# A change to a kernel

A Trainium2 kernel in raw Bass. Each change is traced through the code before it is run; then its result is given, and at the end why.

## The inputs

From the reference program:

~~~python
kernel_name = 'mk_adj_ffn_d1_adj_r2_e4d03a'
~~~

The reference program's inputs, by name, type and shape:

~~~text
x: float32 [16, 512, 256]
adj: float32 [16, 512, 512]
L0_gnn_W1: float32 [512, 256]
L0_gnn_b1: float32 [512]
L0_gnn_gamma: float32 [512]
L0_gnn_beta: float32 [512]
L0_gnn_W2: float32 [256, 512]
L0_gnn_b2: float32 [256]
L0_ffn_weight: float32 [256, 256]
~~~

## The kernel

This version passes the check below. Parts that the changes do not touch are left out, as marked.

~~~python
import concourse.bass as bass
from concourse import mybir
from concourse.alu_op_type import AluOpType as ALU
from contextlib import ExitStack
def adjacency_gnn_then_fp8_ffn(nc, x, adj, W1, b1, gamma, beta, W2, b2, ffn_w, out):
    FP32, FP16, BF16, U32 = mybir.dt.float32, mybir.dt.float16, mybir.dt.bfloat16, mybir.dt.uint32
    ACT = mybir.ActivationFunctionType
    AX = mybir.AxisListType
    PART = 128
    G, C, D = x.shape
    F = W1.shape[0]
    TILES, DT, FT = C // PART, D // PART, F // PART
    assert (TILES, DT, FT) == (4, 2, 4) and G >= 16 and W2.shape == (D, F) and ffn_w.shape == (D, D)
    PAIRS = TILES // 2
    SLOTS = 3
# ... lines 16 to 28 left out
    ROUND_SCALE = float(2 ** 20 - 1)
    ROUND_UP = float(2 ** 20)
# ... lines 31 to 37 stand in the diff
    out_dram = out.rearrange("g (p k) d -> g p k d", k=TILES)
    edge_w_dram = adj[:, 0, :]
    with ExitStack() as ctx:
        def sb(name, shape, dt):
# ... lines 42 to 48 stand in the diff
            for s in shape:
                size *= s
            at, taken[0] = taken[0], taken[0] + size
            part = rows[:, at:at + size]
            return part if len(shape) == 1 else part.rearrange("p (a b) -> p a b", b=shape[1])
        x1 = sb("x1", [PART, G, TILES, D], FP32)
        v = sb("v", [PART, G, TILES, D], FP32)
        w1_hi = sb("w1_hi", [PART, DT, F], FP16)
        w1_lo = sb("w1_lo", [PART, DT, F], FP16)
        w2_hi = sb("w2_hi", [PART, FT, D], FP16)
        w2_lo = sb("w2_lo", [PART, FT, D], FP16)
        wq = sb("wq", [PART, DT, D], BF16)
        b1_all = sb("b1_all", [PART, F], FP32)
# ... lines 62 to 68 stand in the diff
        u_hi = sb("u_hi", [PART, TILES, U_STRIDE], FP16)
        u_lo = sb("u_lo", [PART, TILES, D], FP16)
        m_hi = sb("m_hi", [PART, TILES, D], FP16)
        m_lo = sb("m_lo", [PART, TILES, D], FP16)
        z_hi = sb("z_hi", [PART, DT, C], FP16)
        z_lo = sb("z_lo", [PART, DT, C], FP16)
        h = sb("h", [PART, TILES, F], FP32)
        r_parts = sb("r_parts", [PART, 2, TILES, F], FP16)
        r_hi, r_lo = r_parts[:, 0, :, :], r_parts[:, 1, :, :]
        rT_hi = sb("rT_hi", [PART, TILES, FT, PART], FP16)
        rT_lo = sb("rT_lo", [PART, TILES, FT, PART], FP16)
# ... lines 80 to 82 left out
        xw_hi, xw_lo = ([rT_lo[:, 2 * q + part, :, :].rearrange("p k c -> p (k c)") for q in range(PAIRS)] for part in range(2))
        minus_half, minus_one = small(TILES), small(TILES)
# ... lines 85 to 90 stand in the diff
        row_bound, h_scale, scale_sq, eps_row = small(TILES), small(TILES), small(TILES), small(TILES)
        h_sum, h_neg_mean, h_sq, h_var, h_rstd = small(TILES), small(TILES), small(TILES), small(TILES), small(TILES)
        v_six, v_mv = small(TILES, 6), small(TILES, 2)
        v_var, v_rstd, v_neg_mean, v_shift = small(TILES), small(TILES), small(TILES), small(TILES)
        v_amax, extremes = small(G), small(2, TILES)
        w_amax, w_amax_all, w_safe, w_pow2, w_inv, w_mul = small(4), small(4), small(4), small(4), small(4), small(4)
        dinv_mul, bias_mul, bias_col, bias_floor = small(2), small(1), small(DT), small(2)
        w2_sum, w2_neg_mean = small(DT), small(DT)
        ffn_scale = small(12)
        early_v = v[:, G - 8:G - 2, :, :].rearrange("p g k d -> p (g k d)")
# ... lines 101 to 109 stand in the diff
        w2b = early_x[:, 3072:4096].rearrange("p (k f) -> p k f", k=DT)
        squares_first = [w2b[:, k // 2, (F // 2) * (k % 2):(F // 2) * (k % 2 + 1)].bitcast(BF16) for k in range(TILES)]
        q_abs = [h[:, p, :].bitcast(BF16) for p in range(2)]
        q_sum = [r_parts[:, p, :, :].rearrange("p a b -> p (a b)").bitcast(FP32) for p in range(2)]
        q_rounder = [H[p][:, 0:2, :].rearrange("p a b -> p (a b)").bitcast(BF16) for p in range(2)]
        qT = [HT[p][:, 0:2, :, :].rearrange("p a b c -> p a (b c)").bitcast(BF16) for p in range(2)]
        psum = ctx.enter_context(nc.psum_tensor("banks", [PART, 8, 512], FP32))
        bank = [psum[:, i, :] for i in range(8)]
# ... lines 118 to 122 left out
        def p_bank(n, j):
            return bank[roles(n)[0][j]]
        def d_bank(n):
            return bank[roles(n)[1]]
        def z_bank(n, k):
            return bank[roles(n)[2][k]]
        def xw_bank(n, q):
            p, d, z, w = roles(n)
            return bank[(w, p[0])[q]]
        def a_bank(n, t):
            p, d, z, w = roles(n)
            return bank[(p[1], p[2], p[3], z[0])[t]]
        def p2_bank(n, j):
            p, d, z, w = roles(n)
            return bank[(z[1], w, p[0] if n < G else z[0], d)[j]]
# ... lines 138 to 144 stand in the diff
        ffn_amax_early_bank = d_bank(2)[:, PART:2 * PART]
        vT_banks = [psum[:, 4 + 2 * p:6 + 2 * p, :] for p in range(2)]
        y_banks = [psum[:, 2 * p:2 * p + 2, :] for p in range(2)]
        ffn_amax_bank = bank[0]
        x_in = [sem(f"x_in{i}") for i in range(4)]
        adj_fetched = sem("adj_fetched")
# ... lines 151 to 161 stand in the diff
        amax_rows, amax_T, w2_amax_rows, w2_amax_T, scales_done, bias_floor_done = (
            sem("amax_rows"), sem("amax_T"), sem("w2_amax_rows"), sem("w2_amax_T"), sem("scales_done"), sem("bias_floor_done"))
        ffn_amax_row, base_second = sem("ffn_amax_row"), sem("base_second")
        w2_T, w2T_copied, w2_hi_done, w2_done, beta_w2_done = (
            sem("w2_T"), sem("w2T_copied"), sem("w2_hi_done"), sem("w2_done"), sem("beta_w2_done"))
        x_six_done, x_moments, x_var_done, x_rstd_done = sem("x_six_done"), sem("x_moments"), sem("x_var_done"), sem("x_rstd_done")
        u_done, u_hi_done, u_lo_done, base_half, base_done = (
            sem("u_done"), sem("u_hi_done"), sem("u_lo_done"), sem("base_half"), sem("base_done"))
# ... lines 170 to 176 stand in the diff
        xw_psum, xw_done, xw_hi_done, xw_lo_done = sem("xw_psum"), sem("xw_done"), sem("xw_hi_done"), sem("xw_lo_done")
        a_psum, a_done, relu_done, r_hi_done, r_lo_done = (
            sem("a_psum"), sem("a_done"), sem("relu_done"), sem("r_hi_done"), sem("r_lo_done"))
        mean_done, sq_done, h_var_done, h_rstd_done = sem("mean_done"), sem("sq_done"), sem("h_var_done"), sem("h_rstd_done")
        p2_psum, m2_hi_done, m2_lo_done = sem("p2_psum"), sem("m2_hi_done"), sem("m2_lo_done")
        o_psum, x1_done = sem("o_psum"), sem("x1_done")
        v_six_done, v_moments, v_var_done, v_rstd_done, v_shift_done, v_done, v_amax_done = (
            sem("v_six_done"), sem("v_moments"), sem("v_var_done"), sem("v_rstd_done"), sem("v_shift_done"), sem("v_done"), sem("v_amax_done"))
        extremes_done = sem("extremes_done")
        row_amax_done, row_amax_T, ffn_scales_done = sem("row_amax_done"), sem("row_amax_T"), sem("ffn_scales_done")
        vT_psum, q_abs_done, q_rounder_done, q_sum_done, q_low_done, q_high_done = (
            sem("vT_psum"), sem("q_abs_done"), sem("q_rounder_done"), sem("q_sum_done"), sem("q_low_done"), sem("q_high_done"))
        y_psum, y_done, x1_stored, out_added, out_done, out_stored = (
            sem("y_psum"), sem("y_done"), sem("x1_stored"), sem("out_added"), sem("out_done"), sem("out_stored"))
        block = ctx.enter_context(nc.Block())
        def wait(eng, semaphore, count):
            if count > 0:
                eng.wait_ge(semaphore, count)
        def live(g):
            return 0 <= g < G
        def u_of(g):
            return v[:, g, :, :] if g < 2 else u[:, :, :]
        @block.sync
        def _(sp):
            def fetch_x(g):
                wait(sp, x_in[g % 4], 16 * (g // 4))
                sp.dma_start(x1[:, g, :, :], x_dram[g]).then_inc(x_in[g % 4], 16)
# ... lines 204 to 209 stand in the diff
                sp.dma_start_transpose(HT[g % SLOTS][:, :, :, :].rearrange("p a b c -> p (a b) c"),
                                       H[g % SLOTS][:, :, :].rearrange("p a b -> p (a b)")).then_inc(HT_in[g % SLOTS], 16)
            def transpose_r_hi(g, t):
                sp.wait_ge(r_hi_done, TILES * g + t + 1)
                if t % 2 == 0:
                    wait(sp, xw_lo_done, PAIRS * (g - 1) + t // 2 + 1)
                sp.dma_start_transpose(rT_hi[:, t, :, :], r_hi[:, t, :]).then_inc(rT_hi_in[t], 16)
            def transpose_r_lo(g, t):
                sp.wait_ge(r_lo_done, TILES * g + t + 1)
                if t == 0:
                    wait(sp, p2_psum, TILES * g)
                sp.dma_start_transpose(rT_lo[:, t, :, :], r_lo[:, t, :]).then_inc(rT_lo_in[t], 16)
            def store_x1(g):
                sp.wait_ge(x1_done, TILES * (g + 1))
                sp.dma_start(out_dram[g], x1[:, g, :, :]).then_inc(x1_stored, 16)
            fetch_x(0)
            fetch_adj(0)
# ... lines 227 to 237 stand in the diff
            def transpose_r(g, t):
                transpose_r_hi(g, t)
                transpose_r_lo(g, t)
            def step(n):
                if live(n + 1):
# ... lines 243 to 248 stand in the diff
                if live(n + 3):
                    fetch_x(n + 3)
# ... lines 251 to 263 left out
            for g in range(ADDED, G):
                sp.wait_ge(out_done, g - ADDED + 1)
                sp.dma_start(out_dram[g], x1[:, g, :, :]).then_inc(out_stored, 16)
            sp.wait_ge(x1_stored, 16 * ADDED)
            sp.wait_ge(out_stored, 16 * (G - ADDED))
        @block.gpsimd
        def _(pool):
            nc.gpsimd.memset(ident[:, :], 0.0).then_inc(ident_zero, 1)
            pool.wait_ge(ident_zero, 1)
            nc.gpsimd.affine_select(out=ident[:, :], in_=ident[:, :], compare_op=ALU.not_equal, fill=1.0, base=0,
# ... lines 274 to 277 left out
            nc.gpsimd.memset(eps_f[:, :], EPS * F).then_inc(consts_done, 1)
            nc.gpsimd.memset(u_hi[:, :, D:U_STRIDE], 1.0).then_inc(consts_done, 1)
# ... lines 280 to 288 stand in the diff
                nc.gpsimd.tensor_tensor(u_lo[:, :, :], u_of(g), u_hi[:, :, 0:D], ALU.subtract).then_inc(u_lo_done, 1)
            def base_first_half(g):
                if g == 0:
                    pool.wait_ge(b2_in, 16)
                nc.gpsimd.tensor_tensor(u_of(g), u_of(g), b2_all[:, :].unsqueeze(1).to_broadcast([PART, TILES, D]), ALU.add).then_inc(base_half, 1)
            def base_second_half(g):
                pool.wait_ge(base_half, max(g, 1))
                nc.gpsimd.tensor_tensor(x1[:, g, :, :], x1[:, g, :, :], u_of(g), ALU.add).then_inc(base_done, 1)
# ... lines 297 to 299 left out
            def row_scale(g):
                pool.wait_ge(dinv1_done, g + 1)
                if g == 0:
                    pool.wait_ge(bias_floor_done, 1)
                nc.gpsimd.tensor_scalar(row_bound[:, :], dinv1[:, :], ROW_BOUND, bias_floor[:, 1:2], ALU.mult, ALU.max).then_inc(row_bound_done, 1)
# ... lines 305 to 311 left out
            def h_inverse_std(g):
                pool.wait_ge(sq_done, TILES * (g + 1))
                pool.wait_ge(eps_row_done, g + 1)
                nc.gpsimd.tensor_tensor(h_var[:, :], h_sq[:, :], eps_row[:, :], ALU.add).then_inc(h_var_done, 1)
                pool.wait_ge(h_var_done, g + 1)
                nc.gpsimd.tensor_tensor(h_rstd[:, :], h_var[:, :], minus_half[:, :], ALU.pow).then_inc(h_rstd_done, 1)
            def v_inverse_std(g):
                pool.wait_ge(v_moments, g + 1)
                nc.gpsimd.tensor_tensor(v_var[:, :], v_mv[:, :, 1], eps_col[:, :], ALU.add).then_inc(v_var_done, 1)
                nc.gpsimd.tensor_scalar(v_neg_mean[:, :], v_mv[:, :, 0], -1.0, 0.0, ALU.mult, ALU.add).then_inc(v_var_done, 1)
# ... lines 322 to 324 left out
                nc.gpsimd.tensor_tensor(v_shift[:, :], v_neg_mean[:, :], v_rstd[:, :], ALU.mult).then_inc(v_shift_done, 1)
            def xw_low(g, q):
                pool.wait_ge(xw_hi_done, PAIRS * g + q + 1)
                nc.gpsimd.tensor_tensor(xw_lo[q], xw[q], xw_hi[q], ALU.subtract).then_inc(xw_lo_done, 1)
# ... lines 329 to 345 stand in the diff
            nc.gpsimd.tensor_tensor(w2g, w2_raw, gamma_row.unsqueeze(1).to_broadcast([PART, DT, F]), ALU.mult).then_inc(w2g_done, 1)
            pool.wait_ge(beta_in, 16)
            nc.gpsimd.tensor_tensor(w2b, w2_raw, beta_row.unsqueeze(1).to_broadcast([PART, DT, F]), ALU.mult).then_inc(w2b_done, 1)
            def step(n):
# ... lines 350 to 358 left out
                    row_eps(n)
                if n == 1:
# ... lines 361 to 377 stand in the diff
                    pool.wait_ge(w2_done, 1)
                    base_second_half(0)
# ... lines 380 to 383 left out
            for n in range(G + 1):
                if live(n):
                    pool.wait_ge(q_sum_done, n + 1)
                    wait(pool, y_psum, n - 1)
                    if n < ADDED + 2:
                        pool.wait_ge(q_rounder_done, n + 2)
                    nc.gpsimd.tensor_tensor(qT[n % 2][:, 0, :], q_sum[n % 2][:, 0:C], q_rounder[n % 2][:, 0:C], ALU.subtract).then_inc(q_low_done, 1)
                if ADDED + 2 <= n < G:
                    nc.gpsimd.tensor_tensor(qT[n % 2][:, 1, :], q_sum[n % 2][:, C:2 * C], q_rounder[n % 2][:, C:2 * C], ALU.subtract).then_inc(q_high_done, 1)
                if 0 <= n - 3 < ADDED:
                    pool.wait_ge(y_done, n - 2)
                    nc.gpsimd.dma_start(out_dram[n - 3], x1[:, n - 3, :, :], accum_op=ALU.add).then_inc(out_added, 16)
# ... lines 396 to 405 stand in the diff
                nc.scalar.activation(u_hi[:, :, 0:D], u_of(g), ACT.Copy).then_inc(u_hi_done, 1)
            def m_high(n, j):
                act.wait_ge(binv64_done, TILES * n + j + 1)
                nc.scalar.activation(m_hi[:, j, :], p_bank(n, j)[:, 0:D], ACT.Copy, scale=binv64[:, j:j + 1]).then_inc(m_hi_done, 1)
            def square(g, t):
                act.wait_ge(mean_done, g + 1)
                nc.scalar.activation(squares_first[t] if g == 0 else squares[t], h[:, t, :], ACT.Square, bias=h_neg_mean[:, t:t + 1],
                                     accum_out=h_sq[:, t:t + 1]).then_inc(sq_done, 1)
            def z_high(n, k):
                act.wait_ge(z_psum, DT * n + k + 1)
                nc.scalar.activation(z_hi[:, k, :], z_bank(n, k)[:, :], ACT.Copy, scale=Z_DOWN).then_inc(z_hi_done, 1)
            def normalise_v(g, t):
                act.wait_ge(v_shift_done, g + 1)
                nc.scalar.activation(v[:, g, t, :], x1[:, g, t, :], ACT.Identity,
                                     bias=v_shift[:, t:t + 1], scale=v_rstd[:, t:t + 1]).then_inc(v_done, 1)
            def xw_high(g, q):
                act.wait_ge(xw_done, TILES * g + 2 * q + 2)
                nc.scalar.activation(xw_hi[q], xw[q], ACT.Copy).then_inc(xw_hi_done, 1)
            def relu(n, t):
                act.wait_ge(h_scale_done, n + 1)
                act.wait_ge(a_done, TILES * n + t + 1)
                nc.scalar.activation(h[:, t, :], h[:, t, :], ACT.Relu, scale=h_scale[:, t:t + 1],
                                     accum_out=h_sum[:, t:t + 1]).then_inc(relu_done, 1)
            def r_high(n, t):
                act.wait_ge(relu_done, TILES * n + t + 1)
                nc.scalar.activation(r_hi[:, t, :], h[:, t, :], ACT.Copy).then_inc(r_hi_done, 1)
            def m2_high(n, j):
                act.wait_ge(p2_psum, TILES * (n - 1) + j + 1)
                nc.scalar.activation(m_hi[:, j, :], p2_bank(n, j)[:, 0:D], ACT.Copy, scale=binv[(n - 1) % 2][:, j:j + 1]).then_inc(m2_hi_done, 1)
# ... lines 435 to 447 stand in the diff
                nc.scalar.activation(w1_hi[:, k, :], w1T_banks[k], ACT.Copy, scale=w_mul[:, 0:1]).then_inc(w1_hi_done, 1)
            def sum_w2(o):
                act.wait_ge(w2g_done, 1)
                nc.scalar.activation(w2g[:, o, :], w2g[:, o, :], ACT.Copy, accum_out=w2_sum[:, o:o + 1]).then_inc(w2_sum_done, 1)
            def centre_w2():
                act.wait_ge(w2_sum_done, DT)
                nc.scalar.activation(w2_neg_mean[:, :], w2_sum[:, :], ACT.Copy, scale=-1.0 / F).then_inc(w2_mean_done, 1)
                act.wait_ge(w2_mean_done, 1)
                for o in range(DT):
                    nc.scalar.activation(w2g[:, o, :], w2g[:, o, :], ACT.Identity, bias=w2_neg_mean[:, o:o + 1]).then_inc(w2c_done, 1)
            def bias_through_w2(o):
                act.wait_ge(w2b_done, 1)
                nc.scalar.activation(w2b[:, o, :], w2b[:, o, :], ACT.Copy, accum_out=bias_col[:, o:o + 1]).then_inc(bias_col_done, 1)
            def evict_w2():
                for q in range(PAIRS):
                    act.wait_ge(w2_T, q + 1)
                    nc.scalar.activation(w2T_raw[:, 2 * q:2 * q + 2, :].rearrange("p k d -> p (k d)"), w2T_banks[q], ACT.Copy).then_inc(w2T_copied, 1)
            def split_w2():
# ... lines 466 to 472 stand in the diff
                for j in range(TILES):
                    m_high(0, j)
                split_w1(1)
                z_high(0, 0)
                z_high(0, 1)
                sum_w2(0)
# ... lines 479 to 484 stand in the diff
                bias_through_w2(1)
                relu(0, 1)
# ... lines 487 to 504 left out
            def step(n):
# ... lines 506 to 514 left out
                    square(n - 1, 2)
                    square(n - 1, 3)
# ... lines 517 to 522 stand in the diff
                    normalise_v(n - 2, 0)
                    normalise_v(n - 2, 1)
# ... lines 525 to 529 left out
                if live(n - 1):
                    xw_high(n - 1, 1)
# ... lines 532 to 539 stand in the diff
                if n == G - 1:
                    relu(n, 2)
# ... lines 542 to 569 left out
            def ffn_abs(n):
                act.wait_ge(vT_psum, n + 1)
                wait(act, q_rounder_done, n - 1)
                nc.scalar.activation(q_abs[n % 2], vT_banks[n % 2].rearrange("p k c -> p (k c)"), ACT.Abs,
                                     scale=ffn_scale[:, 8:9]).then_inc(q_abs_done, 1)
            def ffn_out(n):
# ... lines 576 to 578 left out
                nc.scalar.activation(x1[:, n, :, :].rearrange("p k d -> p (k d)"), y_banks[n % 2].rearrange("p b c -> p (b c)"), ACT.Copy,
                                     scale=ffn_scale[:, 7:8]).then_inc(y_done, 1)
# ... lines 581 to 586 left out
        def _(dve):
            chain = [0]
            def link(ins):
# ... lines 590 to 597 stand in the diff
                nc.vector.tensor_tensor(x1[:, 1, :, :], x1[:, 1, :, :], u_of(1), ALU.add).then_inc(base_second, 1)
            def x_stats(g, t):
                if t == 0:
                    dve.wait_ge(x_in[g % 4], 16 * (g // 4 + 1))
                    nc.vector.memset(dve_gate[:, 0:1], 0.0)
# ... lines 603 to 608 stand in the diff
                ins.then_inc(x_moments, 1)
            def x_statistics(g):
# ... lines 611 to 623 stand in the diff
                nc.vector.tensor_scalar(H[g % SLOTS][:, :, :], adj_in, 0.0, None, ALU.not_equal).then_inc(H_done, 1)
            def invert_count(n, j):
                dve.wait_ge(p_psum, TILES * n + j + 1)
                nc.vector.tensor_scalar(count64[:, j:j + 1], p_bank(n, j)[:, D:D + 1], 1.0, 1.0 / M_SCALE, ALU.max, ALU.mult).then_inc(count_done, 1)
                dve.wait_ge(count_done, TILES * n + j + 1)
                nc.vector.reciprocal(binv64[:, j:j + 1], count64[:, j:j + 1]).then_inc(binv64_done, 1)
            def m_low(n, j):
                dve.wait_ge(m_hi_done, TILES * n + j + 1)
                nc.vector.scalar_tensor_tensor(m_lo[:, j, :], p_bank(n, j)[:, 0:D], binv64[:, j:j + 1], m_hi[:, j, :],
                                               ALU.mult, ALU.subtract).then_inc(m_lo_done, 1)
            def keep_binv(n):
# ... lines 635 to 645 stand in the diff
                nc.vector.reciprocal(deg_inv[:, :], deg_safe[:, :]).then_inc(deg_steps, 1)
                dve.wait_ge(deg_steps, 4 * n + 3)
                now = dinv_first[:, :] if n == 0 else dinv
                nc.vector.scalar_tensor_tensor(now, deg, 0.0, deg_inv[:, :], ALU.is_gt, ALU.mult).then_inc(deg_steps, 1)
                dve.wait_ge(deg_steps, 4 * n + 4)
                if n > 0:
                    nc.vector.tensor_scalar(dinv2[n % 2][:, :], now, dinv_mul[:, 1:2], None, ALU.mult).then_inc(dinv2_done, 1)
                nc.vector.tensor_scalar(dinv1[:, :], now, dinv_mul[:, 0:1], None, ALU.mult).then_inc(dinv1_done, 1)
            def v_stats(g, t):
                if g == G - 1:
                    dve.wait_ge(x1_done, TILES * g + t + 1)
                    nc.vector.memset(dve_gate[:, 2:3], 0.0)
                elif t == 0:
                    dve.wait_ge(x1_done, TILES * (g + 1))
                    nc.vector.memset(dve_gate[:, 2:3], 0.0)
                nc.vector.bn_stats(v_six[:, t, :], x1[:, g, t, :]).then_inc(v_six_done, 1)
            def v_aggregate(g):
                dve.wait_ge(v_six_done, TILES * (g + 1))
                nc.vector.memset(dve_gate[:, 3:4], 0.0)
                for t in range(TILES):
                    ins = nc.vector.bn_aggr(v_mv[:, t, :], v_six[:, t, :])
# ... lines 667 to 754 left out
            def finish_w2():
                dve.wait_ge(w2_hi_done, 1)
                nc.vector.scalar_tensor_tensor(w2_lo[:, :, :], w2T_raw, w_mul[:, 1:2], w2_hi[:, :, :],
                                               ALU.mult, ALU.subtract).then_inc(w2_done, 1)
            def round_ffn_weight(part):
                if part == 0:
                    link(nc.vector.tensor_scalar(w_safe[:, 3:4], w_amax_all[:, 3:4], AMAX_FLOOR, None, ALU.max))
                    link(nc.vector.reciprocal(w_inv[:, 3:4], w_safe[:, 3:4]))
                    link(nc.vector.tensor_scalar(w_mul[:, 3:4], w_inv[:, 3:4], FP8_MAX, None, ALU.mult))
                    link(nc.vector.reciprocal(ffn_scale[:, 6:7], w_mul[:, 3:4]))
                if part == 1:
                    link(nc.vector.tensor_scalar(wq_in, ffn_raw, w_mul[:, 3:4], None, ALU.mult))
                if part == 2:
                    link(nc.vector.scalar_tensor_tensor(wq_rounder, wq_in, -1.0, wq_in, ALU.mult, ALU.max))
                if part == 3:
                    link(nc.vector.tensor_scalar(wq_rounder, wq_rounder, ROUND_FLOOR, ROUND_SCALE, ALU.max, ALU.mult))
                if part == 4:
                    link(nc.vector.tensor_tensor(wq_sum, wq_in, wq_rounder, ALU.add))
# ... lines 773 to 784 stand in the diff
                m_low(0, 0)
                invert_count(0, 2)
# ... lines 787 to 793 left out
                z_low(0, 0)
                x_stats(1, 3)
# ... lines 796 to 804 stand in the diff
                w2_magnitude()
                make_h(0, 2)
                w2_and_bias_magnitude()
                make_h(0, 3)
            def step(n):
# ... lines 810 to 812 left out
                if live(n):
# ... lines 814 to 821 left out
                    m_low(n, 2)
                    m_low(n, 3)
# ... lines 824 to 829 stand in the diff
                    v_stats(n - 2, 0)
                    v_stats(n - 2, 1)
# ... lines 832 to 854 left out
                if n == G:
                    xw_low_last(n - 1, 1)
# ... lines 857 to 866 stand in the diff
                        m2_low(n, j)
                    if n > 0 and live(n + 2):
# ... lines 869 to 923 left out
        def _(pe):
            def on_all_partitions(dst, column):
                return nc.tensor.transpose(dst, column.to_broadcast([PART, PART]), ident[:, :])
            def edge_sums(n, j, parts, last=True):
                mask, dst = H[n % SLOTS], p_bank(n, j)
                for k in range(TILES):
                    for part in parts:
# ... lines 931 to 933 left out
                        ins = nc.tensor.matmul(dst[:, 0:cols], mask[:, k, PART * j:PART * (j + 1)], moving,
                                               start=(k == 0 and not low), stop=(k == TILES - 1 and low))
                if last:
                    ins.then_inc(p_psum, 1)
            def transpose_w1():
                pe.wait_ge(w1_in, 16)
                for k in range(DT):
                    for f in range(FT):
                        ins = nc.tensor.transpose(w1T_banks[k][:, PART * f:PART * (f + 1)], w1_raw[:, f, PART * k:PART * (k + 1)], ident[:, :])
# ... lines 943 to 949 stand in the diff
                pe.wait_ge(consts_done, 5)
                pe.wait_ge(H_done, 1)
# ... lines 952 to 954 left out
                    if j == 0:
                        first_maxima()
# ... lines 957 to 980 stand in the diff
                    if d == 0:
                        pe.wait_ge(m_lo_done, TILES * n + k + 1)
                    nc.tensor.matmul(z_bank(n, d)[:, :], m_hi[:, k, PART * d:PART * (d + 1)], HT[n % SLOTS][:, :, k, :], start=(k == 0), stop=False)
                    ins = nc.tensor.matmul(z_bank(n, d)[:, :], m_lo[:, k, PART * d:PART * (d + 1)], HT[n % SLOTS][:, :, k, :],
                                           start=False, stop=(k == TILES - 1))
                ins.then_inc(z_psum, 1)
            def through_w2(n, q):
                g = n - 1
                wait(pe, x1_done, TILES * (n - 1))
# ... lines 990 to 992 left out
                for tt in range(2):
# ... lines 994 to 997 left out
                    for k in range(FT):
                        nc.tensor.matmul(dst, rT_hi[:, t, k, :], w2_hi[:, k, :], start=(k == 0), stop=False)
                        nc.tensor.matmul(dst, rT_hi[:, t, k, :], w2_lo[:, k, :], start=False, stop=False)
                        ins = nc.tensor.matmul(dst, rT_lo[:, t, k, :], w2_hi[:, k, :], start=False, stop=(k == FT - 1))
                ins.then_inc(xw_psum, 1)
            def through_w1(n, t):
                for k in range(DT):
# ... lines 1005 to 1007 left out
                    ins = nc.tensor.matmul(a_bank(n, t)[:, :], lo, w1_hi[:, k, :], start=False, stop=(k == DT - 1))
                ins.then_inc(a_psum, 1)
            def edge_sums2(n, j):
                mask = H[(n - 1) % SLOTS]
                for k in range(TILES):
# ... lines 1013 to 1015 left out
                    ins = nc.tensor.matmul(p2_bank(n, j)[:, 0:D], mask[:, k, PART * j:PART * (j + 1)], lo,
                                           start=False, stop=(k == TILES - 1))
                ins.then_inc(p2_psum, 1)
            def last_edge_sums2():
                mask = H[(G - 1) % SLOTS]
                for q in range(PAIRS):
                    pe.wait_ge(xw_lo_done, PAIRS * (G - 1) + q + 1)
                    for j in range(TILES):
                        for kk in range(2):
# ... lines 1025 to 1028 left out
                            ins = nc.tensor.matmul(p2_bank(G, j)[:, 0:D], stationary, lo, start=False, stop=last)
                        if q == PAIRS - 1:
                            ins.then_inc(p2_psum, 1)
            def last_outputs():
                for q in range(PAIRS):
                    for t in range(TILES):
                        for k in (2 * q, 2 * q + 1):
# ... lines 1036 to 1039 left out
                            ins = nc.tensor.matmul(o_bank(G, t)[:, 0:D], stationary, m_lo[:, k, :], start=False, stop=(k == TILES - 1))
                        if q == PAIRS - 1:
                            ins.then_inc(o_psum, 1)
            def outputs(n):
                for k in range(TILES):
                    pe.wait_ge(m2_lo_done, TILES * (n - 1) + k + 1)
                    for t in range(TILES):
# ... lines 1047 to 1050 left out
                        ins = nc.tensor.matmul(o_bank(n, t)[:, 0:D], stationary, m_lo[:, k, :], start=False, stop=(k == TILES - 1))
                        if k == TILES - 1:
                            ins.then_inc(o_psum, 1)
            def transpose_w2():
                pe.wait_ge(w2c_done, DT)
                pe.wait_ge(dinv1_done, 1)
                for q in range(PAIRS):
                    for kk in range(2):
                        for o in range(DT):
                            f = 2 * q + kk
                            ins = nc.tensor.transpose(w2T_banks[q][:, D * kk + PART * o:D * kk + PART * (o + 1)],
                                                      w2g[:, o, PART * f:PART * (f + 1)], ident[:, :])
                    ins.then_inc(w2_T, 1)
            def spread_w2_maxima():
                pe.wait_ge(a_done, TILES)
                pe.wait_ge(w2_amax_rows, 1)
                on_all_partitions(w2_amax_bank, w_amax[:, 1:2])
                for o in range(DT):
                    ins = nc.tensor.matmul(bias_bank[:, PART * o:PART * (o + 1)], bias_col[:, o:o + 1].to_broadcast([PART, PART]),
# ... lines 1070 to 1079 stand in the diff
                elif live(n):
                    pe.wait_ge(H_done, n + 1)
                    pe.wait_ge(u_lo_done, n + 1)
                    for j in range(TILES):
                        if n == 1 and j >= 2:
                            pe.wait_ge(w2T_copied, j - 1)
# ... lines 1086 to 1098 stand in the diff
                if live(n):
                    if n == 0:
                        pe.wait_ge(w1_done, DT)
# ... lines 1102 to 1109 left out
                elif live(n - 1):
                    pe.wait_ge(dinv1_done, n + 1)
# ... lines 1112 to 1116 left out
            def transpose_v(g):
# ... lines 1118 to 1120 left out
                for k in range(DT):
                    for t in range(TILES):
                        ins = nc.tensor.transpose(vT_banks[g % 2][:, k, PART * t:PART * (t + 1)], v[:, g, t, PART * k:PART * (k + 1)], ident[:, :])
                ins.then_inc(vT_psum, 1)
            def product(g):
# ... lines 1126 to 1129 left out
                for t in range(TILES):
                    for k in range(DT):
                        ins = nc.tensor.matmul(y_banks[g % 2][:, t // 2, D * (t % 2):D * (t % 2 + 1)], qT[g % 2][:, k, PART * t:PART * (t + 1)], wq[:, k, :],
# ... lines 1133 to 1162 left out
~~~

## The check

Each version is built for the chip and then run in the instruction-level simulator with its race detector on. The run must end, and the outputs must be finite and agree with the reference within bounds. A version can fail by a data race, a semaphore race, a deadlock, NaN or inf, wrong values, a read of memory that it has not written, or a refusal by the build. The simulator fills memory that was never written with NaN and refuses most reads of bytes that still belong to an earlier tile.

## Change 1, to the kernel above

~~~diff
--- before.py
+++ after.py
@@ -31,7 +31,6 @@
     ROW_BOUND = 2.0 ** 17
     BIAS_BOUND = 2.0 ** -12
     BOUND_FLOOR = 1e-15
-    W_PAD = 4
     U_STRIDE = D + 2
     x_dram = x.rearrange("g (p k) d -> g p k d", k=TILES)
     adj_dram = adj.rearrange("g (p k) e -> g p k e", k=TILES)
@@ -42,7 +41,7 @@
             return ctx.enter_context(nc.sbuf_tensor(name, shape, dt))
         def sem(name):
             return ctx.enter_context(nc.semaphore(name))
-        rows = sb("rows", [PART, 280], FP32)
+        rows = sb("rows", [PART, 296], FP32)
         taken = [0]
         def small(*shape):
             size = 1
@@ -62,7 +61,7 @@
         b2_all = sb("b2_all", [PART, D], FP32)
         beta_w2 = sb("beta_w2", [PART, D], FP32)
         ident = sb("ident", [PART, PART], FP32)
-        edge_w = sb("edge_w", [PART, TILES, G, W_PAD], BF16)
+        products = sb("products", [PART, C], BF16)
         H = [sb(f"H{s}", [PART, TILES, C], FP16) for s in range(SLOTS)]
         HT = [sb(f"HT{s}", [PART, TILES, TILES, PART], FP16) for s in range(SLOTS)]
         u = sb("u", [PART, TILES, D], FP32)
@@ -85,6 +84,8 @@
         eps_col, eps_f = small(TILES), small(TILES)
         act_gate, dve_gate = small(TILES), small(8)
         x_six, x_mv, x_var, x_rstd = small(TILES, 6), small(TILES, 2), small(TILES), small(TILES)
+        x_neg_mean, x_shift = small(TILES), small(TILES)
+        deg_sums = [small(TILES) for p in range(2)]
         count64, binv64, binv = small(TILES), small(TILES), [small(TILES) for p in range(2)]
         deg_safe, deg_inv = small(TILES), small(TILES)
         dinv_first, dinv1, dinv2 = small(TILES), small(TILES), [small(TILES) for p in range(2)]
@@ -101,9 +102,8 @@
         w1_raw = early_v[:, 0:1024].rearrange("p (k d) -> p k d", k=FT)
         w2_raw = early_v[:, 1024:2048].rearrange("p (k f) -> p k f", k=DT)
         gamma_row, beta_row = early_v[:, 2048:2560], early_v[:, 2560:3072]
-        edge_rows = early_v[:, 3072:3584]
-        edge_cols, edge_rest, edge_rest2 = (early_v[:, 3584 + 64 * i:3648 + 64 * i].rearrange("p (k g) -> p k g", k=TILES) for i in range(3))
-        ffn_raw, wq_in, wq_rounder, wq_sum = (early_v[:, 3776 + 512 * i:4288 + 512 * i] for i in range(4))
+        ffn_raw, wq_in, wq_rounder, wq_sum = (early_v[:, 3072 + 512 * i:3584 + 512 * i] for i in range(4))
+        w_row = [early_v[:, 5120 + 512 * p:5632 + 512 * p] for p in range(2)]
         early_x = x1[:, G - 4:G, :, :].rearrange("p g k d -> p (g k d)")
         w2T_raw = early_x[:, 1024:2048].rearrange("p (k d) -> p k d", k=FT)
         w2g = early_x[:, 2048:3072].rearrange("p (k f) -> p k f", k=DT)
@@ -138,7 +138,7 @@
         def o_bank(n, t):
             p, d, z, w = roles(n)
             return bank[(p[1], p[2], p[3], z[0] if n < G else p[0])[t]]
-        edge_bank, amax_bank = bank[6], bank[6]
+        amax_bank = bank[6]
         w1T_banks = [bank[4], bank[7]]
         w2T_banks = [bank[0], bank[4]]
         w2_amax_bank, bias_bank = bank[5][:, 0:PART], bank[5][:, 2 * PART:4 * PART]
@@ -151,11 +151,11 @@
         HT_in = [sem(f"HT_in{s}") for s in range(SLOTS)]
         rT_hi_in = [sem(f"rT_hi_in{t}") for t in range(TILES)]
         rT_lo_in = [sem(f"rT_lo_in{t}") for t in range(TILES)]
-        w1_in, w2_in, gamma_in, beta_in, b1_in, b2_in, ffn_in, edge_in = (
-            sem("w1_in"), sem("w2_in"), sem("gamma_in"), sem("beta_in"), sem("b1_in"), sem("b2_in"), sem("ffn_in"), sem("edge_in"))
+        w1_in, w2_in, gamma_in, beta_in, b1_in, b2_in, ffn_in = (
+            sem("w1_in"), sem("w2_in"), sem("gamma_in"), sem("beta_in"), sem("b1_in"), sem("b2_in"), sem("ffn_in"))
+        w_in = [sem(f"w_in{p}") for p in range(2)]
         ident_zero, ident_done, consts_done = sem("ident_zero"), sem("ident_done"), sem("consts_done")
-        edge_rows_zero, edge_rows_T, edge_copied, edge_rest_done, edge_w_done, setup_vec = (
-            sem("edge_rows_zero"), sem("edge_rows_T"), sem("edge_copied"), sem("edge_rest_done"), sem("edge_w_done"), sem("setup_vec"))
+        setup_vec, deg_sum_done, x_shift_done, ffn_amax_T = sem("setup_vec"), sem("deg_sum_done"), sem("x_shift_done"), sem("ffn_amax_T")
         w1_T, w1_hi_done, w1_done = sem("w1_T"), sem("w1_hi_done"), sem("w1_done")
         w2g_done, w2b_done, w2_sum_done, w2_mean_done, w2c_done, bias_col_done = (
             sem("w2g_done"), sem("w2b_done"), sem("w2_sum_done"), sem("w2_mean_done"), sem("w2c_done"), sem("bias_col_done"))
@@ -170,7 +170,7 @@
         H_done = sem("H_done")
         p_psum, count_done, binv64_done, binv_done, m_hi_done, m_lo_done = (
             sem("p_psum"), sem("count_done"), sem("binv64_done"), sem("binv_done"), sem("m_hi_done"), sem("m_lo_done"))
-        d_psum, deg_steps, dinv1_done, dinv2_done = sem("d_psum"), sem("deg_steps"), sem("dinv1_done"), sem("dinv2_done")
+        deg_steps, dinv1_done, dinv2_done = sem("deg_steps"), sem("dinv1_done"), sem("dinv2_done")
         row_bound_done, h_scale_done, scale_sq_done, eps_row_done = (
             sem("row_bound_done"), sem("h_scale_done"), sem("scale_sq_done"), sem("eps_row_done"))
         z_psum, z_hi_done, z_lo_done = sem("z_psum"), sem("z_hi_done"), sem("z_lo_done")
@@ -204,6 +204,9 @@
             def fetch_adj(g):
                 wait(sp, H_done, g)
                 sp.dma_start(adj_in, adj_dram[g]).then_inc(adj_fetched, 16)
+            def fetch_w(g):
+                wait(sp, deg_sum_done, TILES * (g - 1))
+                sp.dma_start(w_row[g % 2], edge_w_dram[g].partition_broadcast(PART)).then_inc(w_in[g % 2], 16)
             def transpose_mask(g):
                 sp.wait_ge(H_done, g + 1)
                 wait(sp, o_psum, TILES * (g - 2))
@@ -227,11 +230,13 @@
             sp.dma_start(w1_raw, W1.rearrange("(k p) d -> p k d", p=PART)).then_inc(w1_in, 16)
             fetch_x(1)
             sp.dma_start(b1_all[:, :], b1.partition_broadcast(PART)).then_inc(b1_in, 16)
+            fetch_w(0)
             transpose_mask(0)
             sp.dma_start(w2_raw, W2.rearrange("(k p) f -> p k f", p=PART)).then_inc(w2_in, 16)
             sp.dma_start(gamma_row, gamma.partition_broadcast(PART)).then_inc(gamma_in, 16)
             sp.dma_start(beta_row, beta.partition_broadcast(PART)).then_inc(beta_in, 16)
             fetch_adj(1)
+            fetch_w(1)
             sp.dma_start(ffn_raw.rearrange("p (k d) -> p k d", k=DT), ffn_w.rearrange("(k p) d -> p k d", p=PART)).then_inc(ffn_in, 16)
             sp.dma_start(b2_all[:, :], b2.partition_broadcast(PART)).then_inc(b2_in, 16)
             fetch_x(2)
@@ -243,6 +248,7 @@
                     transpose_mask(n + 1)
                 if live(n + 2):
                     fetch_adj(n + 2)
+                    fetch_w(n + 2)
                 if n == 0:
                     for t in range(TILES):
                         transpose_r(n, t)
@@ -280,9 +286,16 @@
             pool.wait_ge(consts_done, 5)
             def x_inverse_std(g):
                 pool.wait_ge(x_moments, g + 1)
+                if g > 0:
+                    pool.wait_ge(u_done, TILES * g)
                 nc.gpsimd.tensor_tensor(x_var[:, :], x_mv[:, :, 1], eps_col[:, :], ALU.add).then_inc(x_var_done, 1)
-                pool.wait_ge(x_var_done, g + 1)
+                if g > 0:
+                    nc.gpsimd.tensor_scalar(x_neg_mean[:, :], x_mv[:, :, 0], -1.0, 0.0, ALU.mult, ALU.add).then_inc(x_var_done, 1)
+                pool.wait_ge(x_var_done, 2 * g + 1)
                 nc.gpsimd.tensor_tensor(x_rstd[:, :], x_var[:, :], minus_half[:, :], ALU.pow).then_inc(x_rstd_done, 1)
+                if g > 0:
+                    pool.wait_ge(x_rstd_done, g + 1)
+                    nc.gpsimd.tensor_tensor(x_shift[:, :], x_neg_mean[:, :], x_rstd[:, :], ALU.mult).then_inc(x_shift_done, 1)
             def u_low(g):
                 pool.wait_ge(u_hi_done, g + 1)
                 wait(pool, p_psum, TILES * g)
@@ -329,17 +342,7 @@
             def r_low(g, t):
                 pool.wait_ge(r_hi_done, TILES * g + t + 1)
                 nc.gpsimd.tensor_tensor(r_lo[:, t, :], h[:, t, :], r_hi[:, t, :], ALU.subtract).then_inc(r_lo_done, 1)
-            def edge_weight_parts():
-                pool.wait_ge(edge_w_done, 1)
-                nc.gpsimd.tensor_tensor(edge_rest, edge_cols, edge_w[:, :, :, 0], ALU.subtract).then_inc(edge_rest_done, 1)
-                pool.wait_ge(edge_rest_done, 1)
-                nc.gpsimd.tensor_copy(edge_w[:, :, :, 1], edge_rest).then_inc(edge_w_done, 1)
-                pool.wait_ge(edge_w_done, 2)
-                nc.gpsimd.tensor_tensor(edge_rest2, edge_rest, edge_w[:, :, :, 1], ALU.subtract).then_inc(edge_rest_done, 1)
-                pool.wait_ge(edge_rest_done, 2)
-                nc.gpsimd.tensor_copy(edge_w[:, :, :, 2], edge_rest2).then_inc(edge_w_done, 1)
             x_inverse_std(0)
-            edge_weight_parts()
             u_low(0)
             pool.wait_ge(w2_in, 16)
             pool.wait_ge(gamma_in, 16)
@@ -361,17 +364,13 @@
                     x_inverse_std(2)
                 if live(n - 2):
                     v_inverse_std(n - 2)
+                if live(n + 1):
+                    u_low(n + 1)
                 if 0 < n < G:
                     xw_low(n - 1, 0)
                     xw_low(n - 1, 1)
-                if 0 < n < G:
-                    r_low(n, 0)
-                if live(n + 1):
-                    u_low(n + 1)
-                if n == 0:
-                    r_low(n, 0)
-                if live(n):
-                    for t in (1, 2, 3):
+                if live(n):
+                    for t in range(TILES):
                         r_low(n, t)
                 if n == 0:
                     base_first_half(0)
@@ -396,10 +395,14 @@
             pool.wait_ge(out_added, 16 * ADDED)
         @block.scalar
         def _(act):
-            act.wait_ge(edge_rows_zero, 1)
-            act.dma_start(edge_rows[0:G, :], edge_w_dram).then_inc(edge_in, 16)
             act.wait_ge(ident_done, 1)
             nc.scalar.activation(act_gate[:, 0:1], ident[:, 0:1], ACT.Copy)
+            def make_u(g):
+                act.wait_ge(x_shift_done, g)
+                if g > 2:
+                    act.wait_ge(base_done, g - 1)
+                for t in range(TILES):
+                    nc.scalar.activation(u_of(g)[:, t, :], x1[:, g, t, :], ACT.Identity, bias=x_shift[:, t:t + 1], scale=x_rstd[:, t:t + 1]).then_inc(u_done, 1)
             def u_high(g):
                 act.wait_ge(u_done, TILES * (g + 1))
                 wait(act, p_psum, TILES * g)
@@ -435,13 +438,6 @@
             def negative_mean(n):
                 act.wait_ge(relu_done, TILES * (n + 1))
                 nc.scalar.activation(h_neg_mean[:, :], h_sum[:, :], ACT.Copy, scale=-1.0 / F).then_inc(mean_done, 1)
-            def edge_weights():
-                act.wait_ge(edge_rows_T, 1)
-                edge_psum = edge_bank.rearrange("p (k c) -> p k c", k=TILES)[:, :, 0:G]
-                nc.scalar.activation(edge_cols, edge_psum, ACT.Copy).then_inc(edge_copied, 1)
-                act.wait_ge(edge_copied, 1)
-                act.wait_ge(edge_rows_zero, 2)
-                nc.scalar.activation(edge_w[:, :, :, 0], edge_cols, ACT.Copy).then_inc(edge_w_done, 1)
             def split_w1(k):
                 act.wait_ge(scales_done, 1)
                 act.wait_ge(w1_T, k + 1)
@@ -466,7 +462,6 @@
                 act.wait_ge(w2T_copied, PAIRS)
                 act.wait_ge(scales_done, 2)
                 nc.scalar.activation(w2_hi[:, :, :], w2T_raw, ACT.Copy, scale=w_mul[:, 1:2]).then_inc(w2_hi_done, 1)
-            edge_weights()
             u_high(0)
             split_w1(0)
             def first_step():
@@ -479,6 +474,7 @@
                 sum_w2(1)
                 centre_w2()
                 bias_through_w2(0)
+                make_u(1)
                 u_high(1)
                 relu(0, 0)
                 r_high(0, 0)
@@ -517,6 +513,9 @@
                 if n > 1 and live(n):
                     z_high(n, 0)
                     z_high(n, 1)
+                if 0 < n < G - 1:
+                    make_u(n + 1)
+                    u_high(n + 1)
                 if n == G:
                     xw_high(n - 1, 0)
                 if live(n - 2):
@@ -532,8 +531,6 @@
                 if live(n):
                     relu(n, 0)
                     r_high(n, 0)
-                if n > 0 and live(n + 1):
-                    u_high(n + 1)
                 if live(n):
                     relu(n, 1)
                     r_high(n, 1)
@@ -590,8 +587,6 @@
                 chain[0] += 1
                 ins.then_inc(setup_vec, 1)
                 dve.wait_ge(setup_vec, chain[0])
-            nc.vector.memset(edge_rows, 0.0).then_inc(edge_rows_zero, 1)
-            nc.vector.memset(edge_w[:, :, :, :], 0.0).then_inc(edge_rows_zero, 1)
             def make_base_of_1():
                 nc.vector.tensor_tensor(u_of(1), u_of(1), b2_all[:, :].unsqueeze(1).to_broadcast([PART, TILES, D]), ALU.add).then_inc(base_second, 1)
                 dve.wait_ge(base_second, 1)
@@ -603,6 +598,8 @@
                 nc.vector.bn_stats(x_six[:, t, :], x1[:, g, t, :]).then_inc(x_six_done, 1)
             def x_aggregate(g):
                 dve.wait_ge(x_six_done, TILES * (g + 1))
+                if g > 0:
+                    dve.wait_ge(x_rstd_done, g)
                 nc.vector.memset(dve_gate[:, 1:2], 0.0)
                 for t in range(TILES):
                     ins = nc.vector.bn_aggr(x_mv[:, t, :], x_six[:, t, :])
@@ -611,13 +608,17 @@
                 for t in range(TILES):
                     x_stats(g, t)
                 x_aggregate(g)
-            def make_u(g):
-                dve.wait_ge(x_rstd_done, g + 1)
-                if g > 2:
-                    dve.wait_ge(base_done, g - 1)
+            def make_first_u():
+                dve.wait_ge(x_rstd_done, 1)
                 for t in range(TILES):
-                    nc.vector.tensor_scalar(u_of(g)[:, t, :], x1[:, g, t, :], x_mv[:, t, 0:1], x_rstd[:, t:t + 1],
+                    nc.vector.tensor_scalar(u_of(0)[:, t, :], x1[:, 0, t, :], x_mv[:, t, 0:1], x_rstd[:, t:t + 1],
                                             ALU.subtract, ALU.mult).then_inc(u_done, 1)
+            def degree_sum(g, t):
+                dve.wait_ge(w_in[g % 2], 16 * (g // 2 + 1))
+                dve.wait_ge(H_done, g + 1)
+                wait(dve, deg_sum_done, TILES * g + t)
+                nc.vector.scalar_tensor_tensor(products[:, :], H[g % SLOTS][:, t, :], 1.0, w_row[g % 2], ALU.mult, ALU.mult,
+                                               accum_out=deg_sums[g % 2][:, t:t + 1]).then_inc(deg_sum_done, 1)
             def make_mask(g):
                 dve.wait_ge(adj_fetched, 16 * (g + 1))
                 wait(dve, p2_psum, TILES * (g - 2))
@@ -635,11 +636,12 @@
                 dve.wait_ge(binv64_done, TILES * (n + 1))
                 nc.vector.tensor_scalar(binv[n % 2][:, :], binv64[:, :], 1.0 / M_SCALE, None, ALU.mult).then_inc(binv_done, 1)
             def degrees(n):
-                sums, deg, dinv = (d_bank(n)[:, a:b] for a, b in ((0, 16), (16, 20), (20, 24)))
-                dve.wait_ge(d_psum, n + 1)
+                deg, dinv = (d_bank(n)[:, a:b] for a, b in ((16, 20), (20, 24)))
                 if n == 2:
+                    dve.wait_ge(ffn_amax_T, 1)
                     link(nc.vector.tensor_reduce(w_amax_all[:, 3:4], ffn_amax_early_bank, AX.X, ALU.max))
-                nc.vector.tensor_reduce(deg, sums.rearrange("p (k c) -> p k c", c=W_PAD), AX.X, ALU.add).then_inc(deg_steps, 1)
+                dve.wait_ge(deg_sum_done, TILES * (n + 1))
+                nc.vector.tensor_scalar(deg, deg_sums[n % 2][:, :], 1.0, None, ALU.mult).then_inc(deg_steps, 1)
                 dve.wait_ge(deg_steps, 4 * n + 1)
                 nc.vector.tensor_scalar(deg_safe[:, :], deg, SMALLEST, None, ALU.max).then_inc(deg_steps, 1)
                 dve.wait_ge(deg_steps, 4 * n + 2)
@@ -773,12 +775,13 @@
                 if part == 5:
                     link(nc.vector.tensor_tensor(wq[:, :, :].rearrange("p k d -> p (k d)"), wq_sum, wq_rounder, ALU.subtract))
             x_statistics(0)
-            make_u(0)
+            make_first_u()
             make_mask(0)
             w1_magnitude()
             b1_magnitude()
             scale_w1()
             x_stats(1, 0)
+            degree_sum(0, 0)
             def first_step():
                 invert_count(0, 0)
                 invert_count(0, 1)
@@ -796,9 +799,10 @@
                 x_aggregate(1)
                 finish_w1(1)
                 z_low(0, 1)
+                for t in (1, 2, 3):
+                    degree_sum(0, t)
                 degrees(0)
                 keep_binv(0)
-                make_u(1)
                 make_h(0, 0)
                 make_mask(1)
                 make_h(0, 1)
@@ -824,6 +828,8 @@
                     if n == 1:
                         finish_w2()
                         apply_scale_of_w2()
+                        for t in range(TILES):
+                            degree_sum(1, t)
                     degrees(n)
                     keep_binv(n)
                 if live(n - 2):
@@ -857,10 +863,17 @@
                 if live(n):
                     make_h(n, 0)
                 if 0 < n < G - 1:
-                    make_u(n + 1)
+                    degree_sum(n + 1, 0)
+                    degree_sum(n + 1, 1)
                 if live(n):
                     make_h(n, 1)
+                if 0 < n < G - 1:
+                    degree_sum(n + 1, 2)
+                if live(n):
                     make_h(n, 2)
+                if 0 < n < G - 1:
+                    degree_sum(n + 1, 3)
+                if live(n):
                     make_h(n, 3)
                 for j in range(TILES):
                     if live(n - 1):
@@ -943,7 +956,6 @@
                     ins.then_inc(w1_T, 1)
             def first_maxima():
                 pe.wait_ge(amax_rows, 1)
-                pe.wait_ge(edge_copied, 1)
                 on_all_partitions(amax_bank[:, 0:PART], w_amax[:, 0:1]).then_inc(amax_T, 1)
             def first_edge_sums():
                 transpose_w1()
@@ -957,24 +969,14 @@
                 pe.wait_ge(u_lo_done, 1)
                 for j in range(TILES):
                     edge_sums(0, j, ("lo",))
-            def degree_sums(n):
-                pe.wait_ge(HT_in[n % SLOTS], 16 * (n // SLOTS + 1))
-                if n == 0:
-                    pe.wait_ge(edge_w_done, 3)
-                    pe.wait_ge(w1_done, 1)
-                wait(pe, x1_done, TILES * (n - 2) + 1)
-                if n == 2:
-                    pe.wait_ge(ffn_amax_row, 1)
-                    on_all_partitions(ffn_amax_early_bank, w_amax[:, 3:4])
-                for t in range(TILES):
-                    for k in range(TILES):
-                        ins = nc.tensor.matmul(d_bank(n)[:, W_PAD * t:W_PAD * (t + 1)], HT[n % SLOTS][:, t, k, :], edge_w[:, k, n, :],
-                                               start=(k == 0), stop=(k == TILES - 1))
-                ins.then_inc(d_psum, 1)
+            def spread_ffn_maximum():
+                wait(pe, x1_done, 1)
+                pe.wait_ge(ffn_amax_row, 1)
+                on_all_partitions(ffn_amax_early_bank, w_amax[:, 3:4]).then_inc(ffn_amax_T, 1)
             def node_sums(n, d):
                 wait(pe, x1_done, TILES * (n - 2) + d + 2)
-                if n == 0 and d == 0:
-                    pe.wait_ge(HT_in[0], 16)
+                if d == 0:
+                    pe.wait_ge(HT_in[n % SLOTS], 16 * (n // SLOTS + 1))
                 if n == 0 and d == 1:
                     pe.wait_ge(scales_done, 1)
                 for k in range(TILES):
@@ -1070,10 +1072,6 @@
                                            ident[:, :], start=True, stop=True)
                 ins.then_inc(w2_amax_T, 1)
             pe.wait_ge(ident_done, 1)
-            pe.wait_ge(edge_in, 16)
-            for k in range(TILES):
-                ins = nc.tensor.transpose(edge_bank[:, PART * k:PART * (k + 1)], edge_rows[:, PART * k:PART * (k + 1)], ident[:, :])
-            ins.then_inc(edge_rows_T, 1)
             def step(n):
                 if n == 0:
                     first_edge_sums()
@@ -1086,13 +1084,11 @@
                         edge_sums(n, j, ("hi", "lo"))
                         if n == 1 and j == 2:
                             spread_w2_maxima()
-                if 0 < n < G:
-                    degree_sums(n)
+                if n == 2:
+                    spread_ffn_maximum()
                 if live(n):
                     node_sums(n, 0)
                     node_sums(n, 1)
-                if n == 0:
-                    degree_sums(n)
                 if live(n - 1):
                     through_w2(n, 0)
                     through_w2(n, 1)
~~~

### Trace

1. Hunks in order.
- `W_PAD` goes. `rows` grows 280→296 columns.
- `edge_w` is replaced by `products` [128, 512] BF16. New smalls: `x_neg_mean`, `x_shift`, two `deg_sums`.
- In `early_v`, the ffn scratch moves to 3072–5120 and `w_row[0..1]` takes 5120–6144.
- `edge_bank` and the edge semaphores go, and so does `d_psum`. `w_in[2]`, `deg_sum_done`, `x_shift_done` and `ffn_amax_T` arrive.
- SP gains `fetch_w`.
- Pool: `x_inverse_std` makes a shift, the edge parts go, and `u_low` moves ahead of `xw_low`.
- ACT: `make_u` arrives, and `u_high` moves earlier.
- DVE: `make_first_u` and `degree_sum`; `degrees` copies from SBUF; new calls.
- PE: `degree_sums` is replaced by `spread_ffn_maximum`, and the HT wait moves to `node_sums`.

2. Space. The new smalls take 4+4+8 = 16 columns, exactly 280→296. `products` is 1024 B and `edge_w` was 32·G B, so at G = 16 growth is 512+64 = 576 B per partition. `adj_in`, `xw` and `squares` stand in left-out lines, and no total is formed here. This remains a small unresolved risk.

3. `early_v` layout. ffn pieces end at 3072+2048 = 5120, and `w_row` covers 5120–5632 and 5632–6144 of 6144. At 1024 per group, `w_row` is `v[:, G-3]`. Does `normalise_v(G-3)` overwrite it too soon? It runs in ACT step G-1 after `v_shift_done`, which needs `v_moments`. DVE issues that after `degrees(G-1)`, which waits `deg_sum_done` ≥ 4G. All row readers are complete by then, and the last fetch landed before them. Closed.

4. `fetch_w` counts. g=0: wait 0, `w_in[0]`=16. g=1: wait 0, `w_in[1]`=16. g=2: wait 4, so group 0's reads are done, then `w_in[0]`=32. `degree_sum(2)` waits 16·(2//2+1)=32. g=G-1 is fetched in SP step G-3 after 4(G-2). The reader of g-2 has already waited on the full count before g adds to the same semaphore, so neither buffer nor semaphore overlaps.

5. `degree_sum` order. (0,0) sits before `first_step`, (0,1..3) before `degrees(0)`; group 1 precedes `degrees(1)`; group n+1 follows in steps 1..G-2. The waits 4g+t run 0,1,2,…, covering the write-after-write on `products`. `deg_sums[g%2]` is rewritten by g+2 after `degrees(g)`. `H_done` ≥ g+1 is a wait on DVE's own `make_mask`. For n>0 that call is in a left-out line, so its position cannot be quoted.

6. Does the sum equal the old one? Old: `HT[:, t, k, :]` against `edge_w[:, k, n, :]`, that is Σ over e of H[p,t,e]·w[e], with w transposed from natural 128-column chunks. New: `H[:, t, :]` times `w_row` in natural order. These match. Products are rounded to BF16 only in the unused output, while the accumulator target is FP32. The Trainium skill on the vector engine says its compute is FP32 internally; it does not say which operation this instruction's accumulator folds with. Addition is the evident meaning. Both tensor inputs start at partition 0, so no quadrant mismatch arises.

7. PSUM in `degrees`. DVE now writes `deg` into `d_bank(n)[:,16:20]` without `d_psum`. That removes PE's `wait(pe, x1_done, TILES*(n-2)+1)`, its `w1_done` wait, and the edge-data waits. Could another engine still be in that bank? Formerly DVE's `d_psum` wait depended on those events, so any DVE eviction producing `x1_done` had to precede `degrees(n)`. ACT's printed functions show no output-bank eviction, Pool cannot touch PSUM, so the eviction is DVE's. For n=0, `finish_w1(1)` precedes `degrees(0)` on DVE, with the w1 splits before it. PE's transposes of W2 still wait `dinv1_done` ≥ 1. For n=1, bank readers such as `make_h(0,*)` precede on DVE, and `finish_w2` orders the W2 evictions and maxima. Fp32 is the right write width, and DVE reads only the columns it wrote.

8. n=2. `spread_ffn_maximum` waits `x1_done` ≥ 1 and the row maximum, then writes columns 128–255 of `d_bank(2)`. DVE waits `ffn_amax_T` before reading or writing that bank. PE moves on to z banks. `p2_bank(n,3)` is `d_bank(n)`; its reuse wait for live n is `pe.wait_ge(dinv1_done, n + 1)`, and it already had to cover the in-bank `dinv`. The hazard is unchanged.

9. HT. `node_sums(n,0)` now waits 16·(n//3+1): 16 for n=0,1,2, 32 for 3. Its `x1_done` wait at 4(n-2)+2 is stronger than the removed +1. Bank 6 loses only its old edge user, so dropping `edge_copied` exposes nothing.

10. `x_inverse_std`. `x_var_done` after g is 1, 3, 5: 2g+1. Reaching it needs both variance and negative mean. The shift then waits `x_rstd_done` ≥ g+1. Overwriting `x_rstd` or `x_shift` waits `u_done` ≥ 4g, all readers of g-1. `x_aggregate(g)` waits `x_rstd_done` ≥ g. Did the negative mean of g-1 finish reading `x_mv`? The power waited for it, so yes. `x_shift_done` is g for group g, as `make_u(g)` waits.

11. `make_u` on ACT. x1's arrival is ordered through DVE statistics and Pool. For g=3 it waits `base_done` ≥ 2, groups 0 and 2 (group 1 uses `base_second`), so u of group 2 is free. `u_high` waits `u_done` 4(g+1). `make_base_of_1` has no inner wait. Could it now race ACT's write of `u_of(1)`? It already had to follow `u_lo_done` ≥ 2, because Pool reads `u_of(1)`, and that count follows `u_hi_done` and hence `u_done` ≥ 8. The old ordering contains the new one.

12. Deadlock, step 0. ACT `make_u(1)` needs `x_aggregate(1)`, which DVE reaches before anything from ACT's `relu(0,0)`. Pool's `u_low(1)` ahead of `r_low(0,0)` matches ACT, where `u_high(1)` precedes `relu(0,0)`.

13. Deadlock, step 1. SP's `fetch_w(3)` waits 8, which follows `finish_w2`; that needs W2 work already fed by step 0 transposes. ACT `make_u(2)` needs `x_inverse_std(2)`, printed before Pool's `u_low(2)` and `xw_low`. The statistics of group 2 had to precede the old DVE `make_u(2)`, after only `make_h(1,0)`, whose chain needs no `xw_high`.

14. Middle trip n. `make_u(n+1)` needs base of n. If that ran after `r_low(n,3)`, the old DVE order (`make_u(n+1)` before `make_h(n,3)`) would have hung; so it is earlier, and ACT's move past `z_high` does not meet it. `u_low(n+1)` before `xw_low(n-1)` agrees with ACT's `u_high(n+1)` before `xw_high`. At n=G-1 both are skipped.

15. Weighing. No printed line yields a fault. The riskiest new access is DVE's write to `d_bank(n)` without a PE wait, closed by DVE's own eviction order and, at n=2, `dve.wait_ge(ffn_amax_T, 1)`. Residual doubts are the left-out `make_mask` position, the space total, and accumulator semantics. The forecast is that the version passes.

Verdict before the run: it passes the check (chance of passing: 79 in 100).

### Result

The version passed the check. It also gave the right result on a Trainium2 chip.

## Why change 1 passed

A near version failed with a data race:

~~~text
RaceCondition: Single-core race (core 0)
WRITE(products) without proper synchronization with prior op WRITE(products) which is DVE instruction #52, but this WRITE is only synchronized with DVE instructions through #44.
[cut]
~~~

From that version to this one:

~~~diff
--- before.py
+++ after.py
@@ -617,4 +617,5 @@
                 dve.wait_ge(w_in[g % 2], 16 * (g // 2 + 1))
                 dve.wait_ge(H_done, g + 1)
+                wait(dve, deg_sum_done, TILES * g + t)
                 nc.vector.scalar_tensor_tensor(products[:, :], H[g % SLOTS][:, t, :], 1.0, w_row[g % 2], ALU.mult, ALU.mult,
                                                accum_out=deg_sums[g % 2][:, t:t + 1]).then_inc(deg_sum_done, 1)
@@ -863,9 +864,15 @@
                     make_h(n, 0)
                 if 0 < n < G - 1:
-                    for t in range(TILES):
-                        degree_sum(n + 1, t)
+                    degree_sum(n + 1, 0)
+                    degree_sum(n + 1, 1)
                 if live(n):
                     make_h(n, 1)
+                if 0 < n < G - 1:
+                    degree_sum(n + 1, 2)
+                if live(n):
                     make_h(n, 2)
+                if 0 < n < G - 1:
+                    degree_sum(n + 1, 3)
+                if live(n):
                     make_h(n, 3)
                 for j in range(TILES):
~~~

The easiest place to break is `products`. Every `degree_sum` writes all of `products[:, :]`, and groups 0 and 1 issue several in a row on DVE. The sums land in separate columns of `deg_sums`, but the full-size output is one buffer. The passing line is `wait(dve, deg_sum_done, TILES * g + t)`. Calls run in order (0,0), (0,1) and so on, so the count before call (g,t) is 4g+t, exactly the number of earlier writes.

The near version lacked that line. Its waits on `w_in` and `H_done` cover the row and the mask, not the last `products` write. The message reports a write of `products` against DVE instruction #52, synchronized only through #44. The pair is likely two neighbouring `degree_sum` calls; their arguments are not named. The other hunk only spreads the calls between `make_h` calls and adds no wait, so it does not itself order the writes.

The deciding rule behind the message: two writes of the same bytes on DVE need a completed wait or an explicit drain between them, and issue order is not enough. The skill page on the vector engine agrees in kind: its DRAIN does not make a same-engine read-after-write safe. It measures no write-after-write. No printed instruction reads `products`, so wrong sums on a chip from the near version look unlikely (not run).

The trace in hindsight. The forecast was right. Step 5 decided it: the waits "4g+t run 0,1,2,…" cover the write-after-write on `products`, which is the near version's fault. Step 15 ranked the `d_bank(n)` write as riskier; no run shows that one.

Step 11 is false in "`make_base_of_1` has no inner wait": the function prints `dve.wait_ge(base_second, 1)` between its two adds. Only its first add has no wait inside the function.

Step 7 is false in "DVE reads only the columns it wrote": at n=2 it also reads `ffn_amax_early_bank`, columns 128 to 255, written by PE; `ffn_amax_T` orders that.

Steps 5, 11, 13 and 14 rest partly on left-out callers. The pass settles the space, mask-position and accumulator doubts.

To carry over. When a reduction through `accum_out` is added with one shared full-size output, check that each call waits for the previous call's completion, even on one engine and even if nothing reads that output. Count the semaphore value at each call against the calls issued before it.
